# A change to a kernel

A Trainium2 kernel in raw Bass. Each change is traced through the code before it is run; then its result is given, and at the end why.

## The inputs

From the reference program:

~~~python
kernel_name = 'mk_adj_preln_d4_adj_r2_604ab9'
~~~

The reference program's inputs, by name, type and shape:

~~~text
x: float32 [4096, 128]
adj: float32 [4096, 4096]
L0_gnn_W: float32 [128, 128]
L0_gnn_b: float32 [128]
L0_gnn_gamma: float32 [128]
L0_gnn_beta: float32 [128]
L1_gnn_W: float32 [128, 128]
L1_gnn_b: float32 [128]
L2_gnn_W: float32 [128, 128]
L2_gnn_B: float32 [128]
L2_gnn_mu: float32 [1]
L2_gnn_sigma: float32 [1]
L3_gnn_weight: float32 [128, 128]
L3_gnn_bias: float32 [128]
~~~

## The kernel

This version passes the check below. Parts that the changes do not touch are left out, as marked.

~~~python
import concourse.bass as bass
from concourse import mybir
from contextlib import ExitStack
P = 128
N = 4096
PANEL = 512
NP = N // PANEL
B = PANEL // P
NBLK = N // P
TILE_SLOTS = 9
S_SLOTS = 3
KEEP_AT, USE_AT = (0, 2, 3, 5), (-8, -6, -5, -4)
ONES_AHEAD = 2
KEPT_LOAD_AHEAD = 9
Y_SLOTS = 2
MAIN_BANKS, CHAIN_BANKS, SMALL_BANKS = 3, 2, 3
ROW_SUMS_BANK = ("main", 1)
IN, L0, L1A, L1B, L2, L3 = "input", 0, 1, 2, 3, 4
LN_EPS = 1e-5
BN_EPS = 1e-5
DEG_EPS = 1e-6
TINY = 1e-18
CUTOFF = 0.5
LAST_ROW_AFTER = (L0, 0, 4)
X_PAIR_BEHIND_VISIT = {NP - 1: 1, 2 * NP - 1: 2, 4 * NP - 1: 3}
FIRST_ROW = ("norm 0 norm 1", "scale 0 transpose 0", "scale 1 support 0", "transpose 1 support 1", "", "", "", "")
INPUT_ORDERS = {0: ("norm",), 4: ("scale", "transpose"), 5: ("support",)}
LN_SLOTS = 8
KEPT = ("x..x..x.",
# ... lines 30 to 33 left out
        "xx...xxx",
        "x..xx..x",
        "x..x...x")
HOLD = 7
def kept_in_dram(i, j):
    return KEPT[i][j] == "x"
def early_layer0(i, j):
    return j == i + 1 and i < 3
STAGES = {
    IN: [(0, "norm"), (0, "scale"), (0, "transpose"), (0, "support")],
    "batch_norm": [(0, "bn_apply"), (2, "untranspose"), (2, "norm"), (3, "scale")],
    L1A: [(2, "dense")],
    L1B: [(1, "dense"), (2, "norm"), (4, "transpose"), (6, "support")],
# ... lines 47 to 49 left out
MAKES = {("batch_norm", "scale"): (L1A, 2), (L1A, "dense"): (L1B, 2),
         (L1B, "support"): (L2, 2), (L2, "norm"): (L3, 1)}
def sweeps():
    up = range(NP)
    fresh_last = lambda i, rest: [*range(i - 1), *rest, *range(max(i - 1, 0), i)]
    rows = [(i, j, False, j <= i or early_layer0(i, j)) for i in up
            for j in ([0] if i == 1 else []) + fresh_last(i, range(NP - 1, i, -1))[:7 if i != 1 else 6] + [i]]
    l0 = [(i, j, True, False) for i in up for j in range(i + 1, NP) if not early_layer0(i, j)]
    l1a = [(i, j, True, False) for j in up for i in (0, 1)] + [(1, 0, False, True)]
    l1a += [(i, j, True, j < i) for i in range(2, NP) for j in fresh_last(i, range(i, NP))]
    turn = [(1, 1), (2, 2), (0, 0), (1, 0), (2, 1), (2, 0)]
    turn += [(i, j) for i in range(3, NP) for j in fresh_last(i, [i])]
    l1b = [(NP - 1 - i, NP - 1 - j, True, j < i) for i, j in turn]
    l2 = [(i, j, True, j < i) for i, j in turn]
    l3 = [(i, j, True, False) for i in up for j in range(i, NP)]
    return [(None, L0, rows), (L0, None, l0), (L1A, L1B, l1a), (L1B, L2, l1b), (L2, L3, l2), (L3, None, l3)]
class Step:
    def __init__(self, kind, layer=None, i=0, j=0, visit=None, k=None, e=None, bank=None, bank_uses=0, bank_free=None,
                 first=False, last=False, operand=None, products=0, ready=None, stages=None,
                 norm=None, ev=None, ev_free=0, rows=None, rows_free=0, ht=None, ht_free=0, ht_e=None,
                 support=None, diag_free=0, chain_count=0, main_count=0, n=None):
        self.kind, self.layer = kind, layer
        self.i, self.j, self.visit = i, j, visit
        self.k = k
        self.e, self.bank, self.bank_uses = e, bank, bank_uses
        self.bank_free = bank_free
        self.first, self.last = first, last
        self.operand, self.ready = operand, ready
        self.products, self.stages = products, stages
        self.norm = norm
        self.ev, self.ev_free = ev, ev_free
        self.rows, self.rows_free = rows, rows_free
        self.ht, self.ht_free, self.ht_e = ht, ht_free, ht_e
        self.support = support
        self.diag_free = diag_free
        self.chain_count, self.main_count = chain_count, main_count
        self.n = n
class Planner:
    def __init__(self):
        self.steps, self.visits = [], []
        self.tick = 0
        self.count = dict.fromkeys(["product", "main", "chain", "small", "norm", "first_norms", "result", "biased"], 0)
        self.readers = {"ev": [], "rows": [], "ht": []}
        self.open = []
        self.late = []
        self.made_by, self.due, self.made = {}, {}, {}
        self.silu_norms = []
        self.row_adds, self.row_visit = 0, None
        self.groups, self.bank_user = {}, {}
        self.size = {}
    def emit(self, kind, **fields):
        self.steps.append(Step(kind, **fields))
        return self.steps[-1]
    def small(self, kind, **fields):
        e = self.count["small"]
        self.count["small"] += 1
        return self.emit(kind, e=e, bank=e % SMALL_BANKS, bank_uses=e // SMALL_BANKS, **fields)
    def take(self, buffer):
        readers = self.readers[buffer]
        readers.append(None)
        n = len(readers) - 1
        return {buffer: n, buffer + "_free": readers[n - 2] + 1 if n >= 2 else 0}
    def stage(self, panel):
        _, what = panel.stages.pop(0)
        layer, i = panel.layer, panel.i
# ... lines 115 to 125 left out
                s.silu_free = self.silu_norms[s.silu - 2] + 1 if s.silu >= 2 else 0
                self.silu_norms.append(None)
            if layer == L3:
                s.result, s.bias3 = self.count["result"], self.made["bias3"]
                self.count["result"] += 1
        elif what == "untranspose":
            panel.e = self.small("untranspose", layer=layer, i=i, ev=panel.ev, ready=panel.ready).e
            self.readers["ev"][panel.ev] = panel.e
        elif what == "bn_apply":
            ev = self.take("ev")
            panel.ev, panel.ready = ev["ev"], ("bn_applied", i + 1)
            self.emit("bn_apply", i=i, **ev)
        elif what == "norm":
            s = self.emit("norm", layer=layer, i=i, norm=self.count["norm"], rows=None, e=None)
            self.count["norm"] += 1
            if layer == L1B:
                half = self.take("rows")
                panel.rows, s.rows, s.rows_free = half["rows"], half["rows"], half["rows_free"]
            if layer in ("batch_norm", L2):
                s.e = panel.e
            if layer == L1B:
                s.silu, s.biased = panel.silu, panel.biased
                self.silu_norms[s.silu] = s.norm
            panel.norm = s.norm
            made_by = ("norm", s.norm)
        elif what == "scale":
            s = self.emit("scale", layer=layer, i=i, norm=panel.norm)
# ... lines 153 to 168 left out
        if (layer, what) in MAKES:
# ... lines 170 to 172 left out
    def begin(self, layer, i, start, **fields):
        panel = Step("panel", layer=layer, i=i, stages=[(start + d, w) for d, w in STAGES[layer]], **fields)
        self.open.append(panel)
        return panel
# ... lines 177 to 179 left out
        def run(orders):
            words = orders.split()
            while words:
                what, i = words.pop(0), int(words.pop(0))
                if what == "product":
                    j = int(words.pop(0))
                    self.product(visit_of[i, j], L0, i, j, "chain")
                elif what == "degree_row":
                    self.made["degree_row", i] = self.small("degree_row", i=i).e
                else:
                    assert inputs[i].stages[0][1] == what, (what, i)
                    self.stage(inputs[i])
# ... lines 192 to 222 left out
    def run_due(self):
        for panel in self.open:
            while panel.stages and panel.stages[0][0] <= self.tick:
                self.stage(panel)
        self.open = [p for p in self.open if p.stages]
        ready = [t for t in self.late if self.due.get((t[1], t[3]), 1 << 30) <= self.tick]
        kept = [t for t in self.late if t[0] <= len(self.visits) - (HOLD)]
        if kept or ready:
            for t in ready + [t for t in kept if t not in ready]:
                self.late.remove(t)
                self.product(*t, "chain")
            self.run_due()
    def take_until(self, made, what):
        while what not in made:
            self.stage(next(panel for panel in self.open if panel.stages))
    def need(self, layer, j):
        self.take_until(self.made_by, (layer, j))
    def product(self, v, layer, i, j, kind):
        self.need(layer, j)
        key = (kind, layer, i)
        if key not in self.groups:
            taken = [g.bank for g in self.groups.values()]
            free = [(kind, b) for b in range(MAIN_BANKS if kind == "main" else CHAIN_BANKS)]
            if kind == "chain" and layer == L0:
                free += [("main", MAIN_BANKS - 1)]
            free = [b for b in free if b not in taken]
            bank = min(free, key=lambda b: (b[0] != kind, self.bank_user.get(b, (kind, 0))[1]))
            self.groups[key] = Step("group", bank=bank, products=0, bank_free=self.bank_user.get(bank, (kind, 0)))
        g = self.groups[key]
        g.products += 1
        last = g.products == self.size[key]
        k = self.count["product"]
        self.emit("product", k=k, visit=v, layer=layer, i=i, j=j, bank=g.bank, first=g.products == 1,
                  last=last, bank_free=g.bank_free, operand=self.made_by[layer, j])
        self.count["product"] += 1
        self.tick += 1
        if not last:
            return
        del self.groups[key]
        n = self.count[kind]
        self.count[kind] += 1
        self.bank_user[g.bank] = (kind, n + 1)
        if kind == "chain":
            self.emit("chain_evacuate", layer=layer, i=i, bank=g.bank, k=k, main_count=self.count["main"])
            self.made["partial", layer, i] = n + 1
            if (layer, i) == (L0, NP - 1):
                self.take_until(self.made, ("degree_row", i))
                self.emit("layer0_evacuate", i=i, chain_count=n + 1, e=self.made["degree_row", i])
        elif layer == L0:
            self.take_until(self.made, ("degree_row", i))
            self.emit("layer0_evacuate", i=i, bank=g.bank, k=k, chain_count=self.made["partial", layer, i],
                      e=self.made["degree_row", i])
        else:
            ev = self.take("ev")
            self.emit("main_evacuate", layer=layer, i=i, bank=g.bank, k=k,
                      chain_count=self.made.get(("partial", layer, i), 0), **ev)
            self.begin(layer, i, self.tick, ready=("main", n), **ev)
# ... lines 280 to 284 left out
        seeds, masks, freed, before = [], [], [], 0
# ... lines 286 to 288 left out
        def place(k, order, step):
            at.setdefault(k, []).append((order, step))
# ... lines 291 to 341 left out
        first, last = {}, {}
# ... lines 343 to 377 left out
            steps += [Step("load", visit=v) for v in loads.get(t, [])]
        self.steps = steps
    def run(self):
        all_sweeps = sweeps()
        for main, chain, tiles in all_sweeps:
            for i, _, m, ch in tiles:
                for key, on in ((("main", main, i), m), (("chain", chain, i), ch)):
                    self.size[key] = self.size.get(key, 0) + on
        for n, (main, chain, tiles) in enumerate(all_sweeps):
            if main == L1A:
                self.layer0_visits = len(self.visits)
            if chain == L0:
                self.first_sweep(tiles)
# ... lines 391 to 399 left out
            for i, j, m, ch in tiles:
                if (main, i, j) == (L0, 2, NP - 1):
                    self.emit("layer3_degrees")
                v = len(self.visits)
                self.visits.append(Step("visit", i=i, j=j))
                if m:
                    self.product(v, main, i, j, "main")
                if (main, i, j) == LAST_ROW_AFTER:
                    self.made["degree_row", NP - 1] = self.small("degree_row", i=NP - 1).e
                    self.product(self.last_row, L0, NP - 1, NP - 1, "chain")
                if ch:
                    if self.due.get((chain, j), 1 << 30) <= self.tick:
                        self.product(v, chain, i, j, "chain")
# ... lines 413 to 421 left out
def graph_layers_kernel(nc, x_in, adj_in, w0, b0, gamma, beta, w1, b1, w2, b2, mu, sigma, w3, b3, out):
    fp32, bf16 = mybir.dt.float32, mybir.dt.bfloat16
    ACT = mybir.ActivationFunctionType
    ALU = mybir.AluOpType
    steps, visits = Planner().run()
    with ExitStack() as ctx:
        def sb(name, shape):
            return ctx.enter_context(nc.sbuf_tensor(name, shape, fp32))
        def sem(name):
            return ctx.enter_context(nc.semaphore(name))
        kept = nc.dram_tensor("kept_weights", [NP, NP, P, B, PANEL], fp32, kind="Internal").ap()
# ... lines 433 to 437 left out
        partial = sb("partial", [P, NP, PANEL])
        row_acc = recips
        degree_rows = weights[:, 0:2].rearrange("p s b n -> p (s b) n")
        operand_of = {L0: operands[1], L1A: operands[0], L1B: operands[1], L2: operands[0], L3: operands[1]}
        support0 = operands[0]
        sums_t = sb("sums_t", [P, 2, PANEL])
# ... lines 444 to 451 left out
        col_vec = sb("col_vec", [P, 2])
        radial_in = sb("radial_in", [1, 2])
        radial = sb("radial", [P, 5])
        ident = sb("ident", [P, P])
# ... lines 456 to 458 left out
        minus_half = sb("minus_half", [P, NBLK])
# ... lines 460 to 464 left out
        ln_stats = sb("ln_stats", [P, B, 6])
        ln_mv = sb("ln_mv", [P, B, 2])
        ln_var = sb("ln_var", [P, LN_SLOTS, B])
        ln_negmean = sb("ln_negmean", [P, LN_SLOTS, B])
        ln_rstd = sb("ln_rstd", [P, LN_SLOTS, B])
        ln_scale = sb("ln_scale", [P, B])
        ln_shift = sb("ln_shift", [P, LN_SLOTS, B])
        bn_stats = sb("bn_stats", [P, NP, 6])
        bn_mv = sb("bn_mv", [P, 2])
        bn_var = sb("bn_var", [P, 1])
        bn_rstd = sb("bn_rstd", [P, 1])
        bn_affine = sb("bn_affine", [P, 3])
        def psum(name):
            return ctx.enter_context(nc.psum_tensor(name, [P, PANEL], fp32))
        banks = {("main", b): psum(f"main_{b}") for b in range(MAIN_BANKS)}
        banks.update({("chain", b): psum(f"chain_{b}") for b in range(CHAIN_BANKS)})
        small = [psum(f"small_{b}") for b in range(SMALL_BANKS)]
        row_sums = banks[ROW_SUMS_BANK][:, 0:NBLK]
        def by_block(ap):
            return ap.rearrange("p (b n) -> p b n", b=B)
# ... lines 485 to 487 left out
        consts_loaded = sem("consts_loaded")
# ... lines 489 to 493 left out
        products_done = sem("products_done")
        small_done = sem("small_done")
        small_taken = [sem(f"small_taken_{b}") for b in range(SMALL_BANKS)]
        main_taken = sem("main_taken")
        chain_taken = sem("chain_taken")
        rows_added = sem("rows_added")
        folds_done = sem("folds_done")
        sums_read = sem("sums_read")
        blocks_added = sem("blocks_added")
        layer0_out = sem("layer0_out")
        bn_applied = sem("bn_applied")
        normed = sem("normed")
        variance_ready = sem("variance_ready")
        rstd_ready = sem("rstd_ready")
        shift_ready = sem("shift_ready")
        degree_ready = sem("degree_ready")
        operand0_ready = sem("operand0_ready")
        diag_ready = sem("diag_ready")
# ... lines 512 to 515 left out
        bn_affine_ready = sem("bn_affine_ready")
# ... lines 517 to 526 left out
        dve_order = sem("dve_order")
        def on_all(v):
            return v.rearrange("(a n) -> a n", a=1).broadcast_to([P, P])
# ... lines 530 to 535 left out
        CONSTS_LOADED = 16 * len(consts)
        CONSTS_MADE = 4
        def wait_loaded(engine, v):
            engine.wait_ge(tile_loaded[visits[v].slot], 16 * visits[v].turn)
        def tile_of(v):
            slot = visits[v].slot
            return tiles[:, slot, :, :] if slot < TILE_SLOTS else weights[:, S_SLOTS - 1, :, :]
        def wait_taken(engine, e):
            engine.wait_ge(small_taken[e % SMALL_BANKS], e // SMALL_BANKS + 1)
        def wait_slot_free(engine, free):
            if free is None:
                return
            if free[0] == "stored":
                engine.wait_ge(weights_stored[free[1]], 16 * free[2])
            else:
                engine.wait_ge(products_done, free[1])
        def wait_weights(engine, ready):
            if ready[0] == "loaded":
                engine.wait_ge(weights_loaded[ready[1]], 16 * ready[2])
            else:
                engine.wait_ge(weights_masked, ready[1])
                if ready[2]:
                    engine.wait_ge(diagonal_cleared, ready[2])
        block = ctx.enter_context(nc.Block())
        @block.sync
        def _(sp):
            def load_x(pair):
                pair_blocks = slice(2 * B * pair, 2 * B * pair + 2 * B)
                sp.dma_start(x[:, pair_blocks, :], x_in[:, pair_blocks, :]).then_inc(x_loaded[pair], 16)
            load_x(0)
            for s in steps:
                if s.kind == "load":
                    v = visits[s.visit]
                    if v.before is not None:
                        old = visits[v.before]
                        if old.k:
                            sp.wait_ge(products_done, old.k)
                        if old.added:
                            sp.wait_ge(rows_added, old.added)
                        if old.radial:
                            sp.wait_ge(weights_masked, old.radial)
                    sp.dma_start(tile_of(s.visit), adj_in[v.i, v.j, :, :, :]).then_inc(tile_loaded[v.slot], 16)
                    if s.visit in X_PAIR_BEHIND_VISIT:
                        load_x(X_PAIR_BEHIND_VISIT[s.visit])
                elif s.kind == "radial_load":
                    sp.wait_ge(weights_stored[s.stored[0]], 16 * s.stored[1])
                    wait_slot_free(sp, s.free)
                    sp.dma_start(weights[:, s.n % S_SLOTS, :, :], kept[s.i, s.j, :, :, :])\
                        .then_inc(weights_loaded[s.n % S_SLOTS], 16)
        @block.gpsimd
        def _(pool):
            nc.gpsimd.memset(ident[:, :], 0.0).then_inc(zeroed, 1)
            nc.gpsimd.memset(ones[:, :], 1.0).then_inc(consts_made, 1)
            nc.gpsimd.memset(tiny[:, :], TINY).then_inc(consts_made, 1)
            nc.gpsimd.memset(minus_half[:, :], -0.5).then_inc(consts_made, 1)
            pool.wait_ge(zeroed, 1)
            nc.gpsimd.affine_select(out=ident[:, :], in_=ident[:, :], compare_op=ALU.not_equal, fill=1.0, base=0,
                                    pattern=[[-1, P]], channel_multiplier=1).then_inc(consts_made, 1)
            pool.wait_ge(consts_made, CONSTS_MADE)
            pool.wait_ge(first_consts_loaded, 32)
            for s in steps:
                if s.kind == "support" and s.layer == IN:
                    wait_taken(pool, s.e)
                    support = support0[:, B * s.i:B * s.i + B, :]
                    nc.gpsimd.tensor_tensor(support, support, bias_rows[:, 2, :].unsqueeze(1).broadcast_to([P, B, P]), ALU.add)\
                        .then_inc(support0_biased, 1)
                elif s.kind == "norm":
                    h = s.norm % LN_SLOTS
                    pool.wait_ge(variance_ready, s.norm + 1)
                    nc.gpsimd.tensor_tensor(ln_rstd[:, h, :], ln_var[:, h, :], minus_half[:, 0:B], ALU.pow)\
                        .then_inc(rstd_ready, 1)
                    if s.layer in (IN, "batch_norm"):
                        pool.wait_ge(rstd_ready, s.norm + 1)
                        nc.gpsimd.tensor_tensor(ln_shift[:, h, :], ln_negmean[:, h, :], ln_rstd[:, h, :], ALU.mult)\
                            .then_inc(shift_ready, 1)
                elif s.kind == "degrees":
                    blocks = slice(B * s.i, B * s.i + B)
                    pool.wait_ge(sums_read, s.i + 1)
                    nc.gpsimd.tensor_tensor(d0[:, blocks], deg_in[:, blocks], minus_half[:, 0:B], ALU.pow)\
                        .then_inc(degree_ready, 1)
                elif s.kind == "layer3_degrees":
                    pool.wait_ge(degree3_in_ready, 1)
                    nc.gpsimd.tensor_tensor(d3[:, :], deg3_in[:, 0, :], minus_half[:, :], ALU.pow)\
                        .then_inc(degree3_raw, 1)
                elif s.kind == "batch_norm":
                    pool.wait_ge(bn_variance_ready, 1)
                    nc.gpsimd.tensor_tensor(bn_rstd[:, :], bn_var[:, :], minus_half[:, 0:1], ALU.pow)\
                        .then_inc(bn_rstd_ready, 1)
                elif s.kind == "radial_mask" and s.i == s.j:
                    pool.wait_ge(weights_masked, s.ready[1])
                    w = weights[:, s.n % S_SLOTS, :, :]
                    nc.gpsimd.affine_select(out=w, in_=w, compare_op=ALU.not_equal, fill=0.0, base=0,
                                            pattern=[[-P, B], [1, PANEL]], channel_multiplier=-1)\
                        .then_inc(diagonal_cleared, 1)
        @block.scalar
        def _(act):
            order = [0]
            def then(ins):
                order[0] += 1
                ins.then_inc(act_order, 1)
                act.wait_ge(act_order, order[0])
# ... lines 637 to 642 left out
            for s in steps:
# ... lines 644 to 660 left out
                elif s.kind == "degrees":
# ... lines 662 to 669 left out
                    if s.diag_free:
                        act.wait_ge(small_done, s.diag_free)
                    for b in range(B):
                        last = nc.scalar.activation(diag[:, s.i % 2, b, :], ident[:, :], ACT.Copy,
                                                    scale=d0[:, B * s.i + b:B * s.i + b + 1])
                    last.then_inc(diag_ready, 1)
                elif s.kind == "degree_row":
                    nc.scalar.activation(degree_rows[:, s.i, :], small[s.bank][:, :], ACT.Copy)\
                        .then_inc(small_taken[s.bank], 1)
                elif s.kind == "scale":
                    h = s.norm % LN_SLOTS
                    act.wait_ge(shift_ready, s.first_norms + 1)
                    if s.layer == IN and s.rows_free:
                        act.wait_ge(small_done, s.rows_free)
                    for b in range(B):
                        to = rows[:, s.rows % 2, b, :] if s.layer == IN else operand_of[L1A][:, B * s.i + b, :]
                        last = nc.scalar.activation(to, x[:, B * s.i + b, :], ACT.Relu, scale=ln_rstd[:, h, b:b + 1],
                                                    bias=ln_shift[:, h, b:b + 1])
                    last.then_inc(normed, 1)
                elif s.kind == "bn_apply":
                    act.wait_ge(bn_affine_ready, 1)
                    if s.ev_free:
                        act.wait_ge(small_done, s.ev_free)
                    nc.scalar.activation(sums_t[:, s.ev % 2, :], partial[:, s.i, :], ACT.Relu,
                                         scale=bn_affine[:, 0:1], bias=bn_affine[:, 2:3]).then_inc(bn_applied, 1)
                elif s.kind == "dense" and s.layer == L1A:
                    silu_table = True
                    wait_taken(act, s.e)
                    to = operand_of[L1B][:, blocks, :]
                    nc.scalar.activation(to, to, ACT.Silu).then_inc(activated, 1)
                elif s.kind == "dense" and s.layer == L1B:
                    silu_table = True
                    wait_taken(act, s.e)
                    to = silu[:, s.silu % 2, :, :]
                    nc.scalar.activation(to, to, ACT.Silu).then_inc(activated, 1)
                elif s.kind == "dense" and s.layer == L3:
                    wait_taken(act, s.e)
                    act.dma_start(out[PANEL * s.i:PANEL * s.i + PANEL, :].rearrange("(b p) f -> p b f", p=P),
                                  scratch[:, s.result % 2, :, :]).then_inc(stored[s.result % 2], 16)
# ... lines 709 to 728 left out
                elif s.kind == "radial_store":
                    wait_weights(act, s.ready)
                    act.dma_start(kept[s.i, s.j, :, :, :], weights[:, s.n % S_SLOTS, :, :])\
                        .then_inc(weights_stored[s.n % S_SLOTS], 16)
            act.wait_ge(stored[0], 16 * (NP // 2))
            act.wait_ge(stored[1], 16 * (NP // 2))
        @block.vector
        def _(dve):
            order = [0]
            def then(ins):
                order[0] += 1
                ins.then_inc(dve_order, 1)
                dve.wait_ge(dve_order, order[0])
            def over_blocks(ap):
                return ap.unsqueeze(2).broadcast_to([P, B, P])
            def layer_norm(s, to):
                h = s.norm % LN_SLOTS
                xs = x[:, B * s.i:B * s.i + B, :]
                for b in range(B):
                    last = nc.vector.bn_stats(ln_stats[:, b, :], xs[:, b, :])
                then(last)
                for b in range(B):
                    last = nc.vector.bn_aggr(ln_mv[:, b, :], ln_stats[:, b, :])
                then(last)
                if s.layer in (IN, "batch_norm"):
                    if s.norm >= LN_SLOTS:
                        dve.wait_ge(normed, s.norm - LN_SLOTS + 1)
                    then(nc.vector.tensor_scalar(ln_negmean[:, h, :], ln_mv[:, :, 0], -1.0, None, ALU.mult))
                    nc.vector.tensor_scalar(ln_var[:, h, :], ln_mv[:, :, 1], LN_EPS, None, ALU.add)\
                        .then_inc(variance_ready, 1)
                    return
                nc.vector.tensor_scalar(ln_var[:, h, :], ln_mv[:, :, 1], LN_EPS, None, ALU.add)\
                    .then_inc(variance_ready, 1)
                then(nc.vector.tensor_tensor(scratch[:, s.norm % 2, :, :], xs, over_blocks(ln_mv[:, :, 0]), ALU.subtract))
                dve.wait_ge(rstd_ready, s.norm + 1)
                scale = ln_rstd[:, h, :]
                if s.layer == L2:
                    then(nc.vector.tensor_tensor(ln_scale[:, :], scale, d3[:, B * s.i:B * s.i + B], ALU.mult))
                    scale = ln_scale[:, :]
                nc.vector.scalar_tensor_tensor(out=to, in0=scratch[:, s.norm % 2, :, :], scalar=0.0, in1=over_blocks(scale),
                                               op0=ALU.max, op1=ALU.mult).then_inc(normed, 1)
            def add_bias(to, s, n):
                dve.wait_ge(small_done, s.e + 1)
                return nc.vector.tensor_tensor(to, by_block(small[s.bank][:, :]),
                                               bias_rows[:, n, :].unsqueeze(1).broadcast_to([P, B, P]), ALU.add)
            dve.wait_ge(consts_made, CONSTS_MADE)
            for s in steps:
# ... lines 776 to 792 left out
                elif s.kind == "layer3_degrees":
# ... lines 794 to 797 left out
                        .then_inc(degree3_in_ready, 1)
                    dve.wait_ge(degree3_raw, 1)
                    then(nc.vector.tensor_tensor(d3[:, :], d3[:, :], deg3_in[:, 1, :], ALU.mult))
                    dve.wait_ge(consts_loaded, CONSTS_LOADED)
                elif s.kind == "layer0_evacuate":
                    part = partial[:, s.i, :]
                    dve.wait_ge(chain_taken, s.chain_count)
                    if s.k is not None:
                        dve.wait_ge(products_done, s.k + 1)
                        nc.vector.tensor_tensor(part, banks[s.bank][:, :], part, ALU.add)\
                            .then_inc(main_taken, 1)
                        dve.wait_ge(main_taken, s.i + 1)
                    wait_taken(dve, s.e)
                    then(nc.vector.tensor_tensor(part, part, degree_rows[:, s.i, :], ALU.mult))
                    nc.vector.bn_stats(bn_stats[:, s.i, :], part).then_inc(layer0_out, 1)
                elif s.kind == "batch_norm":
                    dve.wait_ge(layer0_out, NP)
                    then(nc.vector.bn_aggr(bn_mv[:, :], bn_stats[:, :, :].rearrange("p n s -> p (n s)")))
                    nc.vector.tensor_scalar(bn_var[:, :], bn_mv[:, 1:2], BN_EPS, None, ALU.add)\
                        .then_inc(bn_variance_ready, 1)
                    dve.wait_ge(bn_rstd_ready, 1)
                    dve.wait_ge(consts_loaded, CONSTS_LOADED)
                    then(nc.vector.tensor_tensor(bn_affine[:, 0:1], bn_rstd[:, :], col_vec[:, 0:1], ALU.mult))
                    then(nc.vector.tensor_tensor(bn_affine[:, 1:2], bn_mv[:, 0:1], bn_affine[:, 0:1], ALU.mult))
                    nc.vector.tensor_tensor(bn_affine[:, 2:3], col_vec[:, 1:2], bn_affine[:, 1:2], ALU.subtract)\
                        .then_inc(bn_affine_ready, 1)
                    dve.wait_ge(small_done, s.e + 1)
                    then(nc.vector.tensor_copy(radial[:, 0:2], small[s.bank][:, P:P + 2]))
                    then(nc.vector.reciprocal(radial[:, 2:3], radial[:, 0:1]))
                    then(nc.vector.tensor_scalar(radial[:, 3:4], radial[:, 1:2], radial[:, 1:2], -2.0, ALU.mult, ALU.mult))
                    nc.vector.reciprocal(radial[:, 4:5], radial[:, 3:4]).then_inc(radial_ready, 1)
                    nc.vector.tensor_copy(bias3[:, :], small[s.bank][:, 0:P]).then_inc(small_taken[s.bank], 1)
                elif s.kind == "main_evacuate":
                    dve.wait_ge(products_done, s.k + 1)
                    if s.ev_free:
                        dve.wait_ge(small_done, s.ev_free)
                    to = sums_t[:, s.ev % 2, :]
                    if s.chain_count:
                        dve.wait_ge(chain_taken, s.chain_count)
                        nc.vector.tensor_tensor(to, banks[s.bank][:, :], partial[:, s.i, :], ALU.add)\
                            .then_inc(main_taken, 1)
                    else:
                        nc.vector.tensor_copy(to, banks[s.bank][:, :]).then_inc(main_taken, 1)
                elif s.kind == "norm":
                    xs = x[:, blocks, :]
                    if s.layer == IN and s.i % 2 == 0:
                        dve.wait_ge(x_loaded[s.i // 2], 16)
                    if s.e is not None:
                        dve.wait_ge(small_done, s.e + 1)
                        nc.vector.tensor_tensor(xs, xs, by_block(small[s.e % SMALL_BANKS][:, :]), ALU.add)\
                            .then_inc(small_taken[s.e % SMALL_BANKS], 1)
                        wait_taken(dve, s.e)
                    if s.layer == L1B:
                        dve.wait_ge(activated, s.biased + 1)
                        then(nc.vector.tensor_tensor(xs, xs, silu[:, s.silu % 2, :, :], ALU.add))
                    if s.layer == L1B:
                        if s.rows_free:
                            dve.wait_ge(small_done, s.rows_free)
                        layer_norm(s, rows[:, s.rows % 2, :, :])
                    elif s.layer == L2:
# ... lines 858 to 902 left out
        def _(pe):
            def wait_operand(made_by):
                what, n = made_by
                if what == "small":
                    wait_taken(pe, n)
                elif what == "activated":
                    pe.wait_ge(activated, n + 1)
                elif what == "norm":
                    pe.wait_ge(normed, n + 1)
            def wait_sums(ready):
                what, n = ready
                if what == "main":
                    pe.wait_ge(main_taken, n + 1)
                else:
                    pe.wait_ge(bn_applied, n)
            pe.wait_ge(consts_made, CONSTS_MADE)
            pe.wait_ge(first_consts_loaded, 32)
            for s in steps:
                if s.bank_uses:
                    pe.wait_ge(small_taken[s.bank], s.bank_uses)
                if s.kind == "product":
                    if s.layer == L2:
                        wait_weights(pe, s.ready)
                        moving = weights[:, s.n % S_SLOTS, :, :]
                    else:
                        wait_loaded(pe, s.visit)
                        moving = tile_of(s.visit)
                    if s.layer == L3 and s.i == s.j:
                        pe.wait_ge(ones_added, B * s.ones)
                    wait_operand(s.operand)
                    group, evacuations = s.bank_free
                    if s.first and s.bank == ROW_SUMS_BANK:
                        pe.wait_ge(sums_read, NP)
                    if s.first and evacuations:
                        pe.wait_ge(main_taken if group == "main" else chain_taken, evacuations)
                    bank = banks[s.bank]
                    for b in range(B):
                        if s.layer == L0:
                            pe.wait_ge(operand0_ready, B * s.operand[1] + b + 1)
                        last = nc.tensor.matmul(bank[:, :], operand_of[s.layer][:, B * s.j + b, :], moving[:, b, :],
                                                start=s.first and b == 0, stop=s.last and b == B - 1)
                    last.then_inc(products_done, 1)
                elif s.kind == "dense":
                    wait_sums(s.ready)
                    for b in range(B):
                        last = nc.tensor.matmul(small[s.bank][:, b * P:b * P + P],
                                                sums_t[:, s.ev % 2, b * P:b * P + P],
                                                w_sb[:, 3 if s.layer == L3 else 1, :], start=True, stop=True)
                    last.then_inc(small_done, 1)
                elif s.kind == "untranspose":
                    wait_sums(s.ready)
                    for b in range(B):
                        last = nc.tensor.transpose(small[s.bank][:, b * P:b * P + P],
                                                   sums_t[:, s.ev % 2, b * P:b * P + P], ident[:, :])
                    last.then_inc(small_done, 1)
                elif s.kind == "transpose":
                    pe.wait_ge(normed, s.norm + 1)
                    for b in range(B):
                        last = nc.tensor.transpose(small[s.bank][:, b * P:b * P + P], rows[:, s.rows % 2, b, :],
                                                   ident[:, :])
                    last.then_inc(small_done, 1)
                elif s.kind == "support":
                    w = 0 if s.layer == IN else 2
                    wait_taken(pe, s.ht_e)
                    for b in range(B):
                        last = nc.tensor.matmul(small[s.bank][:, b * P:b * P + P],
# ... lines 969 to 987 left out
_INS = ["x", "adj", "L0_gnn_W", "L0_gnn_b", "L0_gnn_gamma", "L0_gnn_beta", "L1_gnn_W", "L1_gnn_b", "L2_gnn_W",
        "L2_gnn_B", "L2_gnn_mu", "L2_gnn_sigma", "L3_gnn_weight", "L3_gnn_bias"]
_OUTS = [((4096, 128), "float32")]
def kernel(**inputs):
# ... lines 992 to 997 left out
    for name in _INS:
# ... lines 999 to 1004 left out
        args.append(nc.dram_tensor(f"in_{name}_dram", a.shape, _mybir.dt.from_np(a.dtype), kind="ExternalInput").ap())
    for i, (shape, dtype) in enumerate(_OUTS):
        dt = _mybir.dt.from_np(_np.dtype(dtype))
        args.append(nc.dram_tensor(f"out_{i}_dram", shape, dt, kind="ExternalOutput").ap())
# ... lines 1009 to 1013 left out
~~~

## The check

Each version is built for the chip and then run in the instruction-level simulator with its race detector on. The run must end, and the outputs must be finite and agree with the reference within bounds. A version can fail by a data race, a semaphore race, a deadlock, NaN or inf, wrong values, a read of memory that it has not written, or a refusal by the build. The simulator fills memory that was never written with NaN and refuses most reads of bytes that still belong to an earlier tile.

## Change 1, to the kernel above

~~~diff
--- before.py
+++ after.py
@@ -37,6 +37,8 @@
 HOLD = 7
 def kept_in_dram(i, j):
     return KEPT[i][j] == "x"
+def held_to_the_end(i):
+    return i == NP - 2
 def early_layer0(i, j):
     return j == i + 1 and i < 3
 STAGES = {
@@ -84,6 +86,7 @@
         self.diag_free = diag_free
         self.chain_count, self.main_count = chain_count, main_count
         self.n = n
+        self.held = False
 class Planner:
     def __init__(self):
         self.steps, self.visits = [], []
@@ -129,6 +132,8 @@
                 s.result, s.bias3 = self.count["result"], self.made["bias3"]
                 self.count["result"] += 1
         elif what == "untranspose":
+            if layer == "batch_norm" and i == 0:
+                panel.e_first = self.small("untranspose_first", layer=layer, i=i, ev=panel.ev).e
             panel.e = self.small("untranspose", layer=layer, i=i, ev=panel.ev, ready=panel.ready).e
             self.readers["ev"][panel.ev] = panel.e
         elif what == "bn_apply":
@@ -143,6 +148,8 @@
                 panel.rows, s.rows, s.rows_free = half["rows"], half["rows"], half["rows_free"]
             if layer in ("batch_norm", L2):
                 s.e = panel.e
+            if layer == "batch_norm" and i == 0:
+                s.e_first = panel.e_first
             if layer == L1B:
                 s.silu, s.biased = panel.silu, panel.biased
                 self.silu_norms[s.silu] = s.norm
@@ -262,7 +269,10 @@
         n = self.count[kind]
         self.count[kind] += 1
         self.bank_user[g.bank] = (kind, n + 1)
-        if kind == "chain":
+        if kind == "chain" and layer == L0 and held_to_the_end(i):
+            s = self.emit("layer0_evacuate", i=i, bank=g.bank, k=k, chain_count=n + 1, e=self.made["degree_row", i])
+            s.held = True
+        elif kind == "chain":
             self.emit("chain_evacuate", layer=layer, i=i, bank=g.bank, k=k, main_count=self.count["main"])
             self.made["partial", layer, i] = n + 1
             if (layer, i) == (L0, NP - 1):
@@ -381,7 +391,8 @@
         all_sweeps = sweeps()
         for main, chain, tiles in all_sweeps:
             for i, _, m, ch in tiles:
-                for key, on in ((("main", main, i), m), (("chain", chain, i), ch)):
+                held = main == L0 and held_to_the_end(i)
+                for key, on in ((("main", main, i), m and not held), (("chain", chain, i), ch), (("chain", L0, i), held)):
                     self.size[key] = self.size.get(key, 0) + on
         for n, (main, chain, tiles) in enumerate(all_sweeps):
             if main == L1A:
@@ -403,7 +414,7 @@
                 v = len(self.visits)
                 self.visits.append(Step("visit", i=i, j=j))
                 if m:
-                    self.product(v, main, i, j, "main")
+                    self.product(v, main, i, j, "chain" if main == L0 and held_to_the_end(i) else "main")
                 if (main, i, j) == LAST_ROW_AFTER:
                     self.made["degree_row", NP - 1] = self.small("degree_row", i=NP - 1).e
                     self.product(self.last_row, L0, NP - 1, NP - 1, "chain")
@@ -502,6 +513,11 @@
         blocks_added = sem("blocks_added")
         layer0_out = sem("layer0_out")
         bn_applied = sem("bn_applied")
+        first_applied = sem("first_applied")
+        first_variance = sem("first_variance")
+        first_rstd = sem("first_rstd")
+        first_shift = sem("first_shift")
+        first_scaled = sem("first_scaled")
         normed = sem("normed")
         variance_ready = sem("variance_ready")
         rstd_ready = sem("rstd_ready")
@@ -556,6 +572,9 @@
                 engine.wait_ge(weights_masked, ready[1])
                 if ready[2]:
                     engine.wait_ge(diagonal_cleared, ready[2])
+        def first_half_first(s):
+            return s.layer == "batch_norm" and s.i == 0
+        HALF = B // 2
         block = ctx.enter_context(nc.Block())
         @block.sync
         def _(sp):
@@ -601,6 +620,20 @@
                         .then_inc(support0_biased, 1)
                 elif s.kind == "norm":
                     h = s.norm % LN_SLOTS
+                    if first_half_first(s):
+                        pool.wait_ge(first_variance, 1)
+                        nc.gpsimd.tensor_tensor(ln_rstd[:, h, 0:HALF], ln_var[:, h, 0:HALF], minus_half[:, 0:HALF], ALU.pow)\
+                            .then_inc(first_rstd, 1)
+                        pool.wait_ge(first_rstd, 1)
+                        nc.gpsimd.tensor_tensor(ln_shift[:, h, 0:HALF], ln_negmean[:, h, 0:HALF], ln_rstd[:, h, 0:HALF],
+                                                ALU.mult).then_inc(first_shift, 1)
+                        pool.wait_ge(variance_ready, s.norm + 1)
+                        nc.gpsimd.tensor_tensor(ln_rstd[:, h, HALF:B], ln_var[:, h, HALF:B], minus_half[:, 0:HALF], ALU.pow)\
+                            .then_inc(rstd_ready, 1)
+                        pool.wait_ge(rstd_ready, s.norm + 1)
+                        nc.gpsimd.tensor_tensor(ln_shift[:, h, HALF:B], ln_negmean[:, h, HALF:B], ln_rstd[:, h, HALF:B],
+                                                ALU.mult).then_inc(shift_ready, 1)
+                        continue
                     pool.wait_ge(variance_ready, s.norm + 1)
                     nc.gpsimd.tensor_tensor(ln_rstd[:, h, :], ln_var[:, h, :], minus_half[:, 0:B], ALU.pow)\
                         .then_inc(rstd_ready, 1)
@@ -678,10 +711,15 @@
                         .then_inc(small_taken[s.bank], 1)
                 elif s.kind == "scale":
                     h = s.norm % LN_SLOTS
+                    if first_half_first(s):
+                        act.wait_ge(first_shift, 1)
+                        for b in range(HALF):
+                            nc.scalar.activation(operand_of[L1A][:, b, :], x[:, b, :], ACT.Relu, scale=ln_rstd[:, h, b:b + 1],
+                                                 bias=ln_shift[:, h, b:b + 1]).then_inc(first_scaled, 1)
                     act.wait_ge(shift_ready, s.first_norms + 1)
                     if s.layer == IN and s.rows_free:
                         act.wait_ge(small_done, s.rows_free)
-                    for b in range(B):
+                    for b in range(HALF if first_half_first(s) else 0, B):
                         to = rows[:, s.rows % 2, b, :] if s.layer == IN else operand_of[L1A][:, B * s.i + b, :]
                         last = nc.scalar.activation(to, x[:, B * s.i + b, :], ACT.Relu, scale=ln_rstd[:, h, b:b + 1],
                                                     bias=ln_shift[:, h, b:b + 1])
@@ -690,8 +728,14 @@
                     act.wait_ge(bn_affine_ready, 1)
                     if s.ev_free:
                         act.wait_ge(small_done, s.ev_free)
-                    nc.scalar.activation(sums_t[:, s.ev % 2, :], partial[:, s.i, :], ACT.Relu,
-                                         scale=bn_affine[:, 0:1], bias=bn_affine[:, 2:3]).then_inc(bn_applied, 1)
+                    if s.i == 0:
+                        nc.scalar.activation(sums_t[:, s.ev % 2, 0:HALF * P], partial[:, s.i, 0:HALF * P], ACT.Relu,
+                                             scale=bn_affine[:, 0:1], bias=bn_affine[:, 2:3]).then_inc(first_applied, 1)
+                        nc.scalar.activation(sums_t[:, s.ev % 2, HALF * P:PANEL], partial[:, s.i, HALF * P:PANEL], ACT.Relu,
+                                             scale=bn_affine[:, 0:1], bias=bn_affine[:, 2:3]).then_inc(bn_applied, 1)
+                    else:
+                        nc.scalar.activation(sums_t[:, s.ev % 2, :], partial[:, s.i, :], ACT.Relu,
+                                             scale=bn_affine[:, 0:1], bias=bn_affine[:, 2:3]).then_inc(bn_applied, 1)
                 elif s.kind == "dense" and s.layer == L1A:
                     silu_table = True
                     wait_taken(act, s.e)
@@ -741,6 +785,22 @@
                 dve.wait_ge(dve_order, order[0])
             def over_blocks(ap):
                 return ap.unsqueeze(2).broadcast_to([P, B, P])
+            def first_panel_by_halves(s):
+                h = s.norm % LN_SLOTS
+                for half, e, signal in ((slice(0, HALF), s.e_first, first_variance), (slice(HALF, B), s.e, variance_ready)):
+                    xs = x[:, half, :]
+                    dve.wait_ge(small_done, e + 1)
+                    nc.vector.tensor_tensor(xs, xs, by_block(small[e % SMALL_BANKS][:, :])[:, half, :], ALU.add)\
+                        .then_inc(small_taken[e % SMALL_BANKS], 1)
+                    wait_taken(dve, e)
+                    for b in range(half.start, half.stop):
+                        last = nc.vector.bn_stats(ln_stats[:, b, :], x[:, b, :])
+                    then(last)
+                    for b in range(half.start, half.stop):
+                        last = nc.vector.bn_aggr(ln_mv[:, b, :], ln_stats[:, b, :])
+                    then(last)
+                    nc.vector.tensor_scalar(ln_negmean[:, h, half], ln_mv[:, half, 0], -1.0, None, ALU.mult)
+                    nc.vector.tensor_scalar(ln_var[:, h, half], ln_mv[:, half, 1], LN_EPS, None, ALU.add).then_inc(signal, 1)
             def layer_norm(s, to):
                 h = s.norm % LN_SLOTS
                 xs = x[:, B * s.i:B * s.i + B, :]
@@ -801,26 +861,33 @@
                     dve.wait_ge(consts_loaded, CONSTS_LOADED)
                 elif s.kind == "layer0_evacuate":
                     part = partial[:, s.i, :]
-                    dve.wait_ge(chain_taken, s.chain_count)
-                    if s.k is not None:
+                    if s.held:
+                        wait_taken(dve, s.e)
                         dve.wait_ge(products_done, s.k + 1)
-                        nc.vector.tensor_tensor(part, banks[s.bank][:, :], part, ALU.add)\
-                            .then_inc(main_taken, 1)
-                        dve.wait_ge(main_taken, s.i + 1)
-                    wait_taken(dve, s.e)
-                    then(nc.vector.tensor_tensor(part, part, degree_rows[:, s.i, :], ALU.mult))
+                        nc.vector.tensor_tensor(part, banks[s.bank][:, :], degree_rows[:, s.i, :], ALU.mult)\
+                            .then_inc(chain_taken, 1)
+                        dve.wait_ge(chain_taken, s.chain_count)
+                    else:
+                        dve.wait_ge(chain_taken, s.chain_count)
+                        if s.k is not None:
+                            dve.wait_ge(products_done, s.k + 1)
+                            nc.vector.tensor_tensor(part, banks[s.bank][:, :], part, ALU.add)\
+                                .then_inc(main_taken, 1)
+                            dve.wait_ge(main_taken, s.i + 1)
+                        wait_taken(dve, s.e)
+                        then(nc.vector.tensor_tensor(part, part, degree_rows[:, s.i, :], ALU.mult))
                     nc.vector.bn_stats(bn_stats[:, s.i, :], part).then_inc(layer0_out, 1)
                 elif s.kind == "batch_norm":
                     dve.wait_ge(layer0_out, NP)
                     then(nc.vector.bn_aggr(bn_mv[:, :], bn_stats[:, :, :].rearrange("p n s -> p (n s)")))
                     nc.vector.tensor_scalar(bn_var[:, :], bn_mv[:, 1:2], BN_EPS, None, ALU.add)\
                         .then_inc(bn_variance_ready, 1)
+                    dve.wait_ge(consts_loaded, CONSTS_LOADED)
+                    then(nc.vector.tensor_scalar(bn_affine[:, 1:2], bn_mv[:, 0:1], col_vec[:, 0:1], -1.0, ALU.mult, ALU.mult))
                     dve.wait_ge(bn_rstd_ready, 1)
-                    dve.wait_ge(consts_loaded, CONSTS_LOADED)
-                    then(nc.vector.tensor_tensor(bn_affine[:, 0:1], bn_rstd[:, :], col_vec[:, 0:1], ALU.mult))
-                    then(nc.vector.tensor_tensor(bn_affine[:, 1:2], bn_mv[:, 0:1], bn_affine[:, 0:1], ALU.mult))
-                    nc.vector.tensor_tensor(bn_affine[:, 2:3], col_vec[:, 1:2], bn_affine[:, 1:2], ALU.subtract)\
-                        .then_inc(bn_affine_ready, 1)
+                    nc.vector.tensor_tensor(bn_affine[:, 0:1], bn_rstd[:, :], col_vec[:, 0:1], ALU.mult)
+                    nc.vector.tensor_scalar(bn_affine[:, 2:3], bn_affine[:, 1:2], bn_rstd[:, :], col_vec[:, 1:2],
+                                            ALU.mult, ALU.add).then_inc(bn_affine_ready, 1)
                     dve.wait_ge(small_done, s.e + 1)
                     then(nc.vector.tensor_copy(radial[:, 0:2], small[s.bank][:, P:P + 2]))
                     then(nc.vector.reciprocal(radial[:, 2:3], radial[:, 0:1]))
@@ -842,6 +909,11 @@
                     xs = x[:, blocks, :]
                     if s.layer == IN and s.i % 2 == 0:
                         dve.wait_ge(x_loaded[s.i // 2], 16)
+                    if first_half_first(s):
+                        if s.norm >= LN_SLOTS:
+                            dve.wait_ge(normed, s.norm - LN_SLOTS + 1)
+                        first_panel_by_halves(s)
+                        continue
                     if s.e is not None:
                         dve.wait_ge(small_done, s.e + 1)
                         nc.vector.tensor_tensor(xs, xs, by_block(small[s.e % SMALL_BANKS][:, :]), ALU.add)\
@@ -929,7 +1001,9 @@
                         moving = tile_of(s.visit)
                     if s.layer == L3 and s.i == s.j:
                         pe.wait_ge(ones_added, B * s.ones)
-                    wait_operand(s.operand)
+                    by_half = s.layer == L1A and s.first and s.i == s.j == 0
+                    if not by_half:
+                        wait_operand(s.operand)
                     group, evacuations = s.bank_free
                     if s.first and s.bank == ROW_SUMS_BANK:
                         pe.wait_ge(sums_read, NP)
@@ -939,6 +1013,10 @@
                     for b in range(B):
                         if s.layer == L0:
                             pe.wait_ge(operand0_ready, B * s.operand[1] + b + 1)
+                        if by_half and b < HALF:
+                            pe.wait_ge(first_scaled, b + 1)
+                        elif by_half and b == HALF:
+                            wait_operand(s.operand)
                         last = nc.tensor.matmul(bank[:, :], operand_of[s.layer][:, B * s.j + b, :], moving[:, b, :],
                                                 start=s.first and b == 0, stop=s.last and b == B - 1)
                     last.then_inc(products_done, 1)
@@ -949,9 +1027,15 @@
                                                 sums_t[:, s.ev % 2, b * P:b * P + P],
                                                 w_sb[:, 3 if s.layer == L3 else 1, :], start=True, stop=True)
                     last.then_inc(small_done, 1)
+                elif s.kind == "untranspose_first":
+                    pe.wait_ge(first_applied, 1)
+                    for b in range(HALF):
+                        last = nc.tensor.transpose(small[s.bank][:, b * P:b * P + P],
+                                                   sums_t[:, s.ev % 2, b * P:b * P + P], ident[:, :])
+                    last.then_inc(small_done, 1)
                 elif s.kind == "untranspose":
                     wait_sums(s.ready)
-                    for b in range(B):
+                    for b in range(HALF if first_half_first(s) else 0, B):
                         last = nc.tensor.transpose(small[s.bank][:, b * P:b * P + P],
                                                    sums_t[:, s.ev % 2, b * P:b * P + P], ident[:, :])
                     last.then_inc(small_done, 1)
~~~

### Trace

1. The diff, in order.
- `held_to_the_end(i)` is true for row 6; `Step.held` defaults to False.
- `stage`: batch-norm panel 0 gets an extra small step, `untranspose_first`; its norm carries `e_first`.
- `product`: L0 row 6's closing chain group emits a held `layer0_evacuate` in place of `chain_evacuate`. `run` counts and issues main-sweep row 6 as chain.
- Five semaphores: `first_applied`, `first_variance`, `first_rstd`, `first_shift`, `first_scaled`; also `HALF = 2`.
- GpSimd: norm of panel 0 in halves, slot `h`.
- ScalarE: `scale` and `bn_apply` of panel 0 in halves.
- VectorE: `first_panel_by_halves`, the held evacuation, and rewritten `bn_affine` arithmetic.
- TensorE: first L1A product waits per block; `untranspose_first` writes blocks 0-1, `untranspose` blocks 2-3.

2. Group size of row 6. The first sweep gives `j <= i`, seven chain products (j = 0..6), since `early_layer0` needs i < 3. The l0 list gives (6,7). Size of `("chain", L0, 6)` is 7 + 1 = 8, and `m and not held` adds 0 to the main key. Product (6,7) is issued with "chain", so `last` comes on the eighth. Row 7 stays at 8: seven, plus `self.last_row` after visit (0,4).

3. Are there banks enough? L0 chain groups choose from chain 0, chain 1 and main 2. From the end of the first sweep rows 6 and 7 are both open: two banks. Main rows 0..5 of l0 run one after another, with main 0 and 1 at least free. `taken` covers every open group, so no bank is shared. The interleaving inside `first_sweep` is left out; the printed sweep order opens 6 and 7 last, and a third L0 bank is there for an overlap. Row 6 accumulates with `start` only on its first matmul and no other group starts in its bank, so the written bits survive.

4. Main counts. `self.count["main"]` no longer counts row 6. Rows 0..5 make `main_taken` 1..6, and `dve.wait_ge(main_taken, s.i + 1)` asks 1..6. L1A's first main group is n = 6 and asks 7. Row 6 increments only `chain_taken`. The counts agree.

5. Chain counts. Rows 0..5 take n = 0..5 between them, not all in row order, row 7 closes as n = 6, row 6 as n = 7. The engine of `chain_evacuate` is in left-out lines; suppose it is not VectorE. Can VectorE's held increment race an earlier one? Row 7's `layer0_evacuate` stands earlier on VectorE and does `dve.wait_ge(chain_taken, s.chain_count)` with 7. Only afterwards can the held row increment to 8. The next chain groups are L1B, whose operands come through batch norm, which waits `layer0_out` at NP = 8. So increments 7, 8 and 9 are ordered whichever engine evacuates. The next user of row 6's bank waits `chain_taken` at 8.

6. Held arithmetic. One PSUM input and one SBUF input, output `partial[:, 6, :]`: within VectorE's limit of one PSUM tensor input. Nothing needs the old partial, because all eight products are in the bank. `products_done >= k + 1` covers the matmuls, and `wait_taken(dve, s.e)` covers the copy into `degree_rows[:, 6, :]`. Then `wait_ge(chain_taken, 8)` separates the write from `bn_stats`. Is `made["degree_row", 6]` there without `take_until`? The order that calls for it is in left-out `first_sweep` lines; row 7's degree row is made explicitly after (0,4), long before (6,7), which leaves the earlier rows to the first sweep. Nothing printed makes it late.

7. Batch-norm affine. Old: shift = beta - mean·(rstd·gamma). New column 1 = mean·gamma·(-1), then column 2 = column 1·rstd + beta: equal up to rounding. Column 1 is fenced by `then`. Column 0 has no increment of its own, and the next instruction does not read it. ScalarE reads it after `bn_affine_ready` on the later VectorE instruction. The Trainium skill's page "PSUM — Partial Sum Buffer" states that VectorE's queue is strict FIFO, and that an engine-attached update fires on completion. The `bn_stats` runs, with only `last` fenced, use the same form. Both pointer scalars are [P,1] fp32. `col_vec` is read after the moved `CONSTS_LOADED` wait, and `bn_rstd` after `bn_rstd_ready`. The new scalar pointers have their producers behind waits.

8. Small banks. `untranspose_first` gets e, `untranspose` e + 1, in different banks. Each increments `small_done` once and VectorE takes each once through `then_inc(small_taken[...], 1)`. PE's generic `if s.bank_uses` wait covers the new kind. The first half reads blocks 0-1 of bank e, written by `range(HALF)`; the second reads blocks 2-3 of e + 1, written by `range(HALF, B)`. Unwritten blocks are never read. `readers["ev"]` keeps the later e, so `sums_t` is reused only after both.

9. Could those banks deadlock? VectorE takes the radial bank in the `batch_norm` step, after `bn_affine_ready` and without needing the new step. PE may then transpose, VectorE adds half 0, releases e, then waits on e + 1. PE issues both transposes before anything depending on norm 8, panel 0's norm after batch norm. ScalarE applied both halves in `bn_apply` before reaching `scale`. No cycle.

10. Norm halves. Norms 0..7 are the inputs, so panel 0 is norm 8, h = 0. `dve.wait_ge(normed, 1)` precedes the writes, so norm 0's readers are done. VectorE: add, `wait_taken`, `bn_stats`, `then`, `bn_aggr`, `then`, then negmean and variance. Negmean has no increment; does GpSimd read it safely? It stands directly before the variance instruction on the same FIFO, whose completion gives `first_variance` or `variance_ready`: covered as in step 7. GpSimd waits `first_rstd` before reading the new rstd, and `rstd_ready` at 9 for the second half. `minus_half[:, 0:2]` matches the [P,2] shapes.

11. Is `variance_ready` still one per norm? The first half signals `first_variance`, only the second `variance_ready`; likewise `rstd_ready`, `shift_ready` and `normed` rise once each. `wait_ge(shift_ready, s.first_norms + 1)` stays exact.

12. The first L1A product. l1a starts at (0,0), so `by_half` holds there. b = 0 waits `first_scaled` 1, b = 1 waits 2, b = 2 waits `normed`. ScalarE writes blocks 0 and 1 with one increment each, after `first_shift`. Overwriting `operands[0]` is still behind all of layer 0 through `bn_affine_ready`. The bank waits remain before the loop.

13. `bn_apply` halves: columns 0..255 signal `first_applied`, 256..511 signal `bn_applied`. PE reads exactly the first range after the first signal. The bytes are disjoint; `bn_applied` still becomes i + 1.

14. Left out: `tile_loads` and parts of `run` and `stage`. They may look at step kinds, and the verdict does not rest on them. No printed line shows a fault. The riskiest new access is the held VectorE read of row 6's bank with its own `chain_taken` increment; `dve.wait_ge(products_done, s.k + 1)` and row 7's earlier wait at 7 close it. The forecast is a pass, with the remaining risk in the unseen planner lines.

Verdict before the run: it passes the check (chance of passing: 82 in 100).

### Result

The version passed the check.

## Why change 1 passed

A near version failed with a data race:

~~~text
PsumBankConflict: PSUM bank conflict (core 0): DVE READ(small_1) and the earlier PE WRITE(small_1) both use PSUM bank 6, partitions 0-31, and nothing orders them: the earlier instruction is PE instruction #366 and engine DVE is only synchronized with PE instructions through #364.
Prior Instruction I-4341 :  PE Matmult out=[dt.float32@small_1_set+384:[[512, 128], [1, 128]]] in=[dt.float32@ident_set:[[128, 128], [1, 128]], dt.float32@sums_t_set+384:[[1024, 128], [1, 128]]] start_tensor_calc=True stop_tensor_calc=True is_transpose=True tile_size=(128, 128) tile_position=(0, 0)  update:S[small_done]++1
[cut]
~~~

From that version to this one (the hunks that bear on the fault; one other is left out):

~~~diff
--- before.py
+++ after.py
@@ -133,4 +133,6 @@
                 self.count["result"] += 1
         elif what == "untranspose":
+            if layer == "batch_norm" and i == 0:
+                panel.e_first = self.small("untranspose_first", layer=layer, i=i, ev=panel.ev).e
             panel.e = self.small("untranspose", layer=layer, i=i, ev=panel.ev, ready=panel.ready).e
             self.readers["ev"][panel.ev] = panel.e
@@ -147,4 +149,6 @@
             if layer in ("batch_norm", L2):
                 s.e = panel.e
+            if layer == "batch_norm" and i == 0:
+                s.e_first = panel.e_first
             if layer == L1B:
                 s.silu, s.biased = panel.silu, panel.biased
@@ -785,15 +788,10 @@
             def first_panel_by_halves(s):
                 h = s.norm % LN_SLOTS
-                for half, arrived, count, signal in ((slice(0, HALF), first_untransposed, 1, first_variance),
-                                                     (slice(HALF, B), small_done, s.e + 1, variance_ready)):
+                for half, e, signal in ((slice(0, HALF), s.e_first, first_variance), (slice(HALF, B), s.e, variance_ready)):
                     xs = x[:, half, :]
-                    dve.wait_ge(arrived, count)
-                    from_psum = by_block(small[s.e % SMALL_BANKS][:, :])[:, half, :]
-                    last = nc.vector.tensor_tensor(xs, xs, from_psum, ALU.add)
-                    if half.stop == B:
-                        last.then_inc(small_taken[s.e % SMALL_BANKS], 1)
-                        wait_taken(dve, s.e)
-                    else:
-                        then(last)
+                    dve.wait_ge(small_done, e + 1)
+                    nc.vector.tensor_tensor(xs, xs, by_block(small[e % SMALL_BANKS][:, :])[:, half, :], ALU.add)\
+                        .then_inc(small_taken[e % SMALL_BANKS], 1)
+                    wait_taken(dve, e)
                     for b in range(half.start, half.stop):
                         last = nc.vector.bn_stats(ln_stats[:, b, :], x[:, b, :])
@@ -1030,11 +1028,11 @@
                                                 w_sb[:, 3 if s.layer == L3 else 1, :], start=True, stop=True)
                     last.then_inc(small_done, 1)
+                elif s.kind == "untranspose_first":
+                    pe.wait_ge(first_applied, 1)
+                    for b in range(HALF):
+                        last = nc.tensor.transpose(small[s.bank][:, b * P:b * P + P],
+                                                   sums_t[:, s.ev % 2, b * P:b * P + P], ident[:, :])
+                    last.then_inc(small_done, 1)
                 elif s.kind == "untranspose":
-                    if first_half_first(s):
-                        pe.wait_ge(first_applied, 1)
-                        for b in range(HALF):
-                            last = nc.tensor.transpose(small[s.bank][:, b * P:b * P + P],
-                                                       sums_t[:, s.ev % 2, b * P:b * P + P], ident[:, :])
-                        last.then_inc(first_untransposed, 1)
                     wait_sums(s.ready)
                     for b in range(HALF if first_half_first(s) else 0, B):
~~~

The fragile place is panel 0 after batch norm, where VectorE adds the first half from PSUM while TensorE still transposes the second. The Trainium skill's "PSUM — Partial Sum Buffer" states that two engines on one bank and quadrant at once collide even at disjoint columns, so they must be guarded by bank. The message applies that rule.

The near version put both halves in `small[s.bank]` and released VectorE after the first with `first_untransposed`. VectorE then read `small_1` while PE's transpose into `small_1_set+384`, the last block, was unordered: DVE was synchronized only through PE #364, and the write was #366.

Here `panel.e_first = self.small("untranspose_first", ...)` takes one small number and `untranspose` the next, so `e % SMALL_BANKS` with three banks gives two different banks. Each half waits `dve.wait_ge(small_done, e + 1)` and reads only its own bank. Each bank gets its own `small_taken` increment, which PE awaits through `if s.bank_uses` before reuse. The kernel before the change waited for the whole four-block transpose through `small_done`. The simulator pass itself settles nothing about the chip; no chip run is shown.

The trace in hindsight. The forecast was right. Step 8 decided it: two small numbers, two banks, one `small_done` and one `small_taken` increment each. Steps 7 and 10 lean on FIFO order plus the completion of a later instruction to cover an earlier unsignalled write; the page gives FIFO and completion of the signalling instruction, so that cover is an inference. The pass shows only that the checker accepts it. The row 6 counts recompute: seven plus one products, `main_taken` reaching 6 for rows 0 to 5. Step 3's overlap, step 5's closing order and step 6's degree row rested partly on left-out `first_sweep` lines; the pass shows only that none of them did harm in the simulator.

To carry over. When a consumer on another engine is released after half of a PSUM tile, check that the producer's remaining writes go to a different bank (or quadrant), or are ordered with the consumer's access by a wait; disjoint columns of one bank are not enough.
